# A change to a kernel

A Trainium2 kernel in Tile for eight cores. Each change is traced through the code before it is run; then its result is given, and at the end why.

## The inputs

From the reference program:

~~~python
kernel_name = 'mk_conv_seq_d2_conv_nchw256_r2_6fe9de'
~~~

The reference program's inputs, by name, type and shape, before any split over the cores:

~~~text
x: bfloat16 [8, 128, 32, 32]
L0_conv_norm_w: bfloat16 [128]
L0_conv_norm_b: bfloat16 [128]
L0_conv_wq: bfloat16 [128, 128]
L0_conv_bq: bfloat16 [128]
L0_conv_wk: bfloat16 [128, 128]
L0_conv_bk: bfloat16 [128]
L0_conv_wv: bfloat16 [128, 128]
L0_conv_bv: bfloat16 [128]
L0_conv_wp: bfloat16 [128, 128]
L0_conv_bp: bfloat16 [128]
L1_conv_w1: bfloat16 [49, 32]
L1_conv_b1: bfloat16 [32]
L1_conv_w2: bfloat16 [32, 3]
L1_conv_b2: bfloat16 [3]
L1_conv_wr: bfloat16 [128, 128]
~~~

## The kernel

This version passes the check below. Parts that the changes do not touch are left out, as marked.

~~~python
import numpy as np
import ml_dtypes
from concourse import mybir, bass
from concourse.replica_groups import get_cc_xor_peer_info
NP = 35
NQ = 4
def input_shard_spec():
    return {"x": (("core_a", "core_b", "hbm"), None, None, None)}
def _spectral():
    p = np.arange(NP)
    n = np.arange(32)
    c0 = 1 / np.sqrt(32 * NP)
    ph = 2 * np.pi * (p[:, None] / NP - n[None, :] / 32)
    interior = c0 * np.cos(ph[..., None] * np.arange(-15, 16)).sum(-1)
# ... lines 15 to 19 left out
def _consts():
# ... lines 21 to 23 left out
    half = [(i, j) for i, j in offs if i > 0 or (i == 0 and j >= 0)]
    fi = np.array([i for i, _ in half], float)
    fj = np.array([j for _, j in half], float)
    wt = np.array([1.0 if (i, j) == (0, 0) else 2.0 for i, j in half])
    early, mid, fwdc, fp = {}, {}, {}, {}
    early["ident"] = np.eye(128)
    early["ones"] = np.ones((128, 128))
    early["mean"] = np.full((128, 1), 1 / 128)
    fold = np.zeros((128, 25))
    for k, (i, j) in enumerate(half):
# ... lines 34 to 36 left out
    tok = np.arange(1024)
    tn, tm = tok // 32, tok % 32
    ang = 2 * np.pi * (tn[:, None] * fi[None] + tm[:, None] * fj[None]) / 32
    fe = np.concatenate([
        np.cos(ang) / 32, np.sin(ang) / 32,
        at.T[tn, :] * e[tm][:, None],
        at.T[tm, :] * e[tn][:, None],
    ], axis=1)
    mid["fe"] = fe.reshape(8, 128, 122).transpose(1, 0, 2).reshape(128, 8 * 122)
    a144 = np.zeros((128, 144))
    for j in range(4):
        a144[j * 32:(j + 1) * 32, j * 36:(j + 1) * 36] = at.T
    mid["a144"] = a144
    fwd = np.zeros((128, 108))
    for j in range(3):
        fwd[j * 32:(j + 1) * 32, j * 36:(j + 1) * 36] = at.T
    mid["fwd"] = fwd
    cr = np.zeros((128, 12, 3, 36))
    for q in range(36):
        cr[64:96, q // 3, q % 3, :] = -sn[q] * np.outer(e, sn)
    mid["cr"] = cr.reshape(128, 12 * 108)
    fx = np.zeros((128, 1024))
    fx[0:36] = at[:, tn] * e[tm][None]
    fx[36:72] = at[:, tm] * e[tn][None]
    mid["fx"] = fx
    s2 = sn[:NP] ** 2
    ck = np.zeros((128, 3, 36))
    for t in range(3):
        a = 2 * np.pi * (fi[:, None] * p[None] + fj[:, None] * t) / NP
        ck[0:25, t, :NP] = np.cos(a)
        ck[25:50, t, :NP] = np.sin(a)
        ck[0:25, t, 35] = np.cos(a) @ s2
        ck[25:50, t, 35] = np.sin(a) @ s2
    a = 2 * np.pi * fi[:, None] * p[None] / NP
    ck[50:75, 2, :NP] = np.cos(a)
    ck[75:100, 2, :NP] = np.sin(a)
    mid["ck"] = ck.reshape(128, 108)
    ai = 2 * np.pi * fi[:, None] * p[None] / NP
    aj = 2 * np.pi * fj[:, None] * p[None] / NP
    s35 = sn[:NP][None]
    L = np.zeros((128, 72))
    L[0:25, 0:35], L[25:50, 0:35] = np.cos(ai) * s35, np.sin(ai) * s35
    L[0:25, 36:71], L[25:50, 36:71] = np.cos(aj) * s35, np.sin(aj) * s35
    mid["kl"] = L
    mk = np.zeros((128, 72))
    mk[0:36, 36:72] = 1
    mk[36:72, 0:36] = 1
    mid["mask"] = mk
    rk = np.zeros((128, 85))
    b = 2 * np.pi * fj[:, None] * 3 * np.arange(12)[None] / NP
    rk[0:25, 0:12] = wt[:, None] * np.cos(b)
    rk[25:50, 0:12] = -wt[:, None] * np.sin(b)
    rk[50:75, 11] = wt * (np.cos(aj) @ s2 - 1)
    rk[75:100, 11] = -wt * (np.sin(aj) @ s2)
    rk[0:25, 12] = wt
    R = np.zeros((50, 72))
    R[0:25, 0:35], R[25:50, 0:35] = np.cos(ai) * s35, -np.sin(ai) * s35
    R[0:25, 36:71], R[25:50, 36:71] = np.cos(aj) * s35, -np.sin(aj) * s35
    rk[0:50, 13:85] = np.concatenate([wt, wt])[:, None] * R
    mid["rk"] = rk
    ee = np.zeros((108, 12, 32))
    for q in range(36):
        j = q % 3
        ee[j * 36:(j + 1) * 36, q // 3, :] = -sn[q] * np.outer(sn, e)
    ee[72:108, 11, :] += at
    inv = ee[:, :, :, None] * at[35][None, None, None, :]
    for q in range(NP):
        j = q % 3
        inv[j * 36:(j + 1) * 36, q // 3] += at[:, :, None] * at[q][None, None, :]
    inv[107, 11] = 0
    inv = inv.reshape(108, 12, NQ, 1024 // NQ).transpose(0, 2, 1, 3).reshape(108, 12 * 1024)
    g8 = np.zeros((128, 128))
    for g in range(16):
        g8[g * 8:(g + 1) * 8, g * 8:(g + 1) * 8] = 1 / 8
    fp["g8"] = g8
    G = np.zeros((128, 3))
    for h in range(4):
        G[h * 25:(h + 1) * 25, 0] = -0.25 * (fi ** 2 + fj ** 2)
        G[h * 25:(h + 1) * 25, 1] = 0.25 * (fj ** 2 - fi ** 2)
        G[h * 25:(h + 1) * 25, 2] = 0.25 * 2 * fi * fj
# ... lines 117 to 122 stand in the diff
def _pack(d, dt):
    off, cols, o = {}, [], 0
    for k, v in d.items():
        off[k] = (o, v.shape[1])
        cols.append(v)
        o += v.shape[1]
    return np.ascontiguousarray(np.concatenate(cols, axis=1).astype(dt)), off
def kernel(tc, ins, outs):
    nc = tc.nc
    bf, f32, i32 = mybir.dt.bfloat16, mybir.dt.float32, mybir.dt.int32
    AF, OP = mybir.ActivationFunctionType, mybir.AluOpType
    AX = mybir.AxisListType.X
    ET = mybir.EngineType
    V, A, P, G = nc.vector, nc.scalar, nc.tensor, nc.gpsimd
    out = outs[0]
    S = 128 ** -0.5
    QW = 1024 // NQ
    early, mid, inv, fp = _consts()
    c1, o1 = _pack(early, ml_dtypes.bfloat16)
    c2, o2 = _pack(mid, ml_dtypes.bfloat16)
    cf, of = _pack(fp, np.float32)
    d1 = nc.inline_tensor(c1, name="cst1")
    d2 = nc.inline_tensor(c2, name="cst2")
    d3 = nc.inline_tensor(cf, name="cstf")
    d4 = nc.inline_tensor(np.ascontiguousarray(inv.astype(ml_dtypes.bfloat16)), name="csti")
    with tc.sbuf_pool(name="sb", bufs=1) as sb, tc.psum_pool(name="ps", bufs=1) as ps:
        uid = [0]
# ... lines 150 to 162 stand in the diff
        xsrc = ins["x"][:, :, :, :].rearrange("b c h w -> (b c) (h w)")
        wq, wk, wv, wp, wr = (T([128, 128], name=f"w{i}") for i in range(5))
        t1 = T([128, c1.shape[1]], name="c1")
        tf = T([128, cf.shape[1]], f32, name="cf")
        t2 = T([128, c2.shape[1]], name="c2")
        ti = T([108, 12 * 1024], name="ci")
        junk = T([128, 512], name="junk")
        mrow = T([1, 132], name="mrow")
        vp = T([128, 8, 129], name="vp")
        w1 = T([49, 32], name="w1")
        def C(k):
            if k in o1:
                o, w = o1[k]
                return t1[:, o:o + w]
            o, w = o2[k]
            return t2[:, o:o + w]
        def F(k):
            o, w = of[k]
            return tf[:, o:o + w]
        ident, ones = C("ident"), C("ones")
        def vec(eng, n, dt=bf):
            t = T([128, 1], dt, name=n)
            eng.dma_start(out=t[:], in_=ins[n][:].rearrange("(p o) -> p o", o=1))
            return t
        def warm(n, cols=512, bank=0):
            for _ in range(n):
                P.matmul(B(bank, 0, cols), junk[:, 0:128], junk[:, 0:cols], start=True, stop=True)
        def keep(n):
            for _ in range(n):
                P.matmul(B(3, 256, 512), junk[:, 0:128], junk[:, 0:256], start=False, stop=False, skip_group_check=True)
        order_all = {ET.PE, ET.Activation, ET.DVE, ET.Pool, ET.SP}
        sched = tc.manual_schedule(engines=order_all)
        sched.__enter__()
# ... lines 196 to 206 stand in the diff
        nc.sync.dma_start(out=wp[:], in_=ins["L0_conv_wp"][:, :])
        nc.sync.dma_start(out=wv[:], in_=ins["L0_conv_wv"][:, :])
# ... lines 209 to 285 stand in the diff
        def scores(ih, jp, dg=None):
            for jj in range(2):
                j = 2 * jp + jj
                P.matmul(B(2 * (jp % 2) + jj), x[:, 128 * j:128 * j + 128], h[:, 512 * ih:512 * ih + 512],
# ... lines 290 to 324 stand in the diff
        xe = T([128, 72], name="xe")
        mag = T([128, 25], name="mag")
        sq = T([128, 50], f32, name="sq")
        m2 = T([128, 25], f32, name="m2")
# ... lines 329 to 338 stand in the diff
        def magnitude_b():
            V.tensor_copy(xe[:], B(7, 50, 122))
            A.activation(lm[:], m2[:], AF.Ln, bias=F("tiny"))
# ... lines 342 to 392 stand in the diff
        with tc.If(flag > 0):
            for ih in range(2):
                dg = T([128, 4, 128], name="dg")
                for t in range(4):
                    i0 = 512 * ih + 128 * t
# ... lines 398 to 421 stand in the diff
            P.matmul(B(k)[0:108, :], C("fwd")[0:96, :], Vt[:, 4 * k:4 * k + 4, :].rearrange("p b c -> p (b c)"),
                     start=True, stop=False, skip_group_check=True)
        def fwd_fix(k):
            for b in range(4):
# ... lines 426 to 499 stand in the diff
                            Kf[:, b0:b0 + n].unsqueeze(2).to_broadcast([108, n, 128]), OP.mult)
        def apply_act(b):
            A.activation(Y[:, b, :], B(b // 4, 128 * (b % 4), 128 * (b % 4) + 128)[0:108, :], AF.Copy, scale=Kf[:, b:b + 1])
        xs = T([72, 128], name="xs")
        kas = T([72, 72], name="kas")
# ... lines 505 to 528 stand in the diff
            for arm in tc.SwitchCoreId([ET.Pool, ET.SP]):
# ... lines 530 to 540 stand in the diff
~~~

## The check

Each version is built for the chip and then run in the instruction-level simulator with its race detector on. The run must end, and the outputs must be finite and agree with the reference within bounds. A version can fail by a data race, a semaphore race, a deadlock, NaN or inf, wrong values, a read of memory that it has not written, or a refusal by the build. The simulator fills memory that was never written with NaN and refuses most reads of bytes that still belong to an earlier tile. Tile gives a tile its slot at its first write; tiles of one tag take their slots in the order in which the code first writes them, while other ready work may be reordered; a deadlock over slots is found when the kernel is built.

## Change 1, to the kernel above

~~~diff
--- before.py
+++ after.py
@@ -117,6 +117,8 @@
     fp["g"] = G
     fp["zero1"] = np.zeros((128, 1))
     fp["eps6"] = np.full((128, 1), 1e-6)
+    fp["one"] = np.ones((128, 1))
+    fp["mhalf"] = np.full((128, 1), -0.5)
     fp["eps8"] = np.full((128, 1), 1e-8)
     fp["tiny"] = np.full((128, 1), 2.0 ** -100)
     return early, mid, inv, fp
@@ -150,13 +152,13 @@
         def T(shape, dt=bf, name=None):
             uid[0] += 1
             return sb.tile(shape, dt, name=f"{name or 't'}_{uid[0]}")
-        bank_tiles = [ps.tile([128, 1024], f32, name="p01", offset=0), ps.tile([128, 1024], f32, name="p23", offset=4096)]
-        bank_tiles += [ps.tile([128, 512], f32, name=f"p{k}", offset=2048 * k) for k in range(4, 8)]
+        low = ps.tile([128, 2048], f32, name="p03", offset=0)
+        high = [ps.tile([128, 512], f32, name=f"p{k}", offset=2048 * k) for k in range(4, 8)]
+        pair = [low[:, 0:1024], low[:, 1024:2048]]
         def B(b, c0=0, c1=512):
             if b < 4:
-                o = 512 * (b % 2)
-                return bank_tiles[b // 2][:, o + c0:o + c1]
-            return bank_tiles[b - 2][:, c0:c1]
+                return low[:, 512 * b + c0:512 * b + c1]
+            return high[b - 4][:, c0:c1]
         def Bb(b, c0=0, c1=1024):
             return B(b, c0 // 2, c1 // 2).bitcast(bf)
         x = T([128, 1024], name="x")
@@ -196,11 +198,11 @@
         V.memset(junk[:], 0.0)
         A.preload_act_table_set("natural_log_exp_and_others")
         nc.sync.dma_start(out=x[:, 0:512], in_=xsrc[:, 0:512])
-        nc.sync.dma_start(out=x[:, 512:1024], in_=xsrc[:, 512:1024])
+        A.dma_start(out=x[:, 512:1024], in_=xsrc[:, 512:1024])
+        nc.sync.dma_start(out=wq[:], in_=ins["L0_conv_wq"][:, :])
         A.dma_start(out=wk[:], in_=ins["L0_conv_wk"][:, :])
-        nc.sync.dma_start(out=wq[:], in_=ins["L0_conv_wq"][:, :])
+        nc.sync.dma_start(out=t1[:], in_=d1[:, :])
         A.dma_start(out=tf[:], in_=d3[:, :])
-        nc.sync.dma_start(out=t1[:], in_=d1[:, :])
         nw = vec(G, "L0_conv_norm_w", f32)
         nb = vec(G, "L0_conv_norm_b")
         bq = vec(G, "L0_conv_bq")
@@ -209,77 +211,82 @@
         bv = vec(nc.sync, "L0_conv_bv")
         bp = vec(nc.sync, "L0_conv_bp")
         nc.sync.dma_start(out=wr[:], in_=ins["L1_conv_wr"][:, :])
+        half = T([128, 1], f32, name="half")
+        G.memset(half[:], -0.5)
         G.memset(mrow[:, 32:33], 1.0)
         G.memset(vp[:, :, 128:129], 1.0)
         G.dma_start(out=w1[:], in_=ins["L1_conv_w1"][:, :])
         G.dma_start(out=mrow[:, 0:32], in_=ins["L1_conv_b1"][:].rearrange("(o p) -> o p", o=1))
         G.dma_start(out=mrow[:, 33:129], in_=ins["L1_conv_w2"][:, :].rearrange("(o h) k -> o (h k)", o=1))
         G.dma_start(out=mrow[:, 129:132], in_=ins["L1_conv_b2"][:].rearrange("(o p) -> o p", o=1))
-        G.dma_start(out=t2[:], in_=d2[:, :])
-        for k in range(NQ):
-            G.dma_start(out=ti[:, 12 * QW * k:12 * QW * (k + 1)], in_=d4[:, 12 * QW * k:12 * QW * (k + 1)])
         st = T([128, 12], f32, name="st")
         mv = T([128, 2], f32, name="mv")
         for k in range(2):
             V.bn_stats(st[:, 6 * k:6 * k + 6], x[:, 512 * k:512 * k + 512])
         V.bn_aggr(mv[:], st[:])
         V.scalar_tensor_tensor(mv[:, 1:2], mv[:, 0:1], mv[:, 0:1], mv[:, 1:2], OP.mult, OP.add)
-        warm(6)
+        warm(7)
         P.matmul(B(1, 0, 128), wq[:], wk[:], start=True, stop=True)
         wg = T([128, 128], name="wg")
         wgn = T([128, 128], name="wgn")
         A.copy(wg[:], B(1, 0, 128))
         A.activation(wgn[:], B(1, 0, 128), AF.Copy, scale=nw[:])
+        warm(1)
         xT = T([128, 8, 128], name="xT")
-        for j in range(4):
-            P.transpose(Bb(5, 128 * j, 128 * j + 128), x[:, 128 * j:128 * j + 128], ident)
+        def turn(j0, j1):
+            for j in range(j0, j1):
+                P.transpose(Bb(5, 128 * j, 128 * j + 128), x[:, 128 * j:128 * j + 128], ident)
+        turn(0, 2)
         P.matmul(B(7, 0, 2), F("g8"), mv[:], start=True, stop=True)
-        for j in range(4, 8):
-            P.transpose(Bb(5, 128 * j, 128 * j + 128), x[:, 128 * j:128 * j + 128], ident)
+        wT = T([128, 128], name="wT")
+        wpT = wT[:]
+        P.transpose(Bb(6, 0, 128), wp[:], ident)
+        A.copy(wpT, Bb(6, 0, 128))
+        turn(2, 6)
         P.matmul(B(3, 0, 1), wg[:], nb[:], start=True, stop=False)
         P.matmul(B(3, 0, 1), wk[:], bq[:], start=False, stop=False)
+        P.matmul(B(4, 256, 384), wv[:], wpT, start=True, stop=True)
+        turn(6, 8)
+        warm(2)
         msq = T([128, 1], f32, name="msq")
         V.tensor_scalar(msq[:], B(7, 0, 1), B(7, 0, 1), -1.0, OP.mult, OP.mult)
         veps = T([128, 1], f32, name="veps")
         V.scalar_tensor_tensor(veps[:], msq[:], 1e-6, B(7, 1, 2), OP.add, OP.add)
         nmean = T([128, 1], name="nmean")
         V.tensor_scalar_mul(nmean[:], B(7, 0, 1), -1.0)
-        lnv = T([128, 1], f32, name="lnv")
-        A.activation(lnv[:], veps[:], AF.Ln, bias=F("zero1"))
         rstd = T([128, 1], f32, name="rstd")
-        A.activation(rstd[:], lnv[:], AF.Exp, bias=F("zero1"), scale=-0.5)
-        for k, w in enumerate((wp, wr)):
-            P.transpose(Bb(6, 128 * k, 128 + 128 * k), w[:], ident)
-        wT = T([128, 256], name="wT")
-        A.copy(wT[:], Bb(6, 0, 256))
-        wpT, wrT = wT[:, 0:128], wT[:, 128:256]
-        V.tensor_copy(xT[:, 0:4, :], Bb(5, 0, 512).rearrange("p (j c) -> p j c", j=4))
-        warm(2)
+        G.tensor_tensor(rstd[:], veps[:], half[:], OP.pow)
+        wpv = T([128, 128], name="wpv")
+        A.copy(wpv[:], B(4, 256, 384))
+        wpvn = T([128, 128], name="wpvn")
+        A.activation(wpvn[:], B(4, 256, 384), AF.Copy, scale=nw[:])
         wga = T([128, 128], name="wga")
         V.tensor_scalar_mul(wga[:], wgn[:], rstd[:])
         ga = T([128, 1], f32, name="ga")
         V.tensor_mul(ga[:], rstd[:], nw[:])
+        wpva = T([128, 128], name="wpva")
+        A.activation(wpva[:], wpvn[:], AF.Copy, scale=rstd[:])
+        P.matmul(B(3, 0, 1), wga[:], nmean[:], start=False, stop=True)
         P.matmul(B(2), wga[:], x[:, 0:512], start=True, stop=True)
-        P.matmul(B(3, 0, 1), wga[:], nmean[:], start=False, stop=True)
-        P.matmul(B(4), wga[:], x[:, 512:1024], start=True, stop=True)
+        P.matmul(B(7), wga[:], x[:, 512:1024], start=True, stop=True)
         apb = T([128, 1], f32, name="apb")
         V.tensor_mul(apb[:], B(3, 0, 1), ga[:])
-        gb = T([128, 1], name="gb")
         h = T([128, 1024], name="h")
         V.tensor_scalar(h[:, 0:256], B(2, 0, 256), ga[:], apb[:], OP.mult, OP.add)
         A.activation(h[:, 256:512], B(2, 256, 512), AF.Identity, bias=apb[:], scale=ga[:])
-        P.matmul(B(6, 256, 384), wv[:], wpT, start=True, stop=True)
-        V.scalar_tensor_tensor(gb[:], nmean[:], ga[:], nb[:], OP.mult, OP.add)
-        wpv = T([128, 128], name="wpv")
-        wpva = T([128, 128], name="wpva")
-        V.tensor_copy(wpv[:], B(6, 256, 384))
-        V.tensor_scalar_mul(wpva[:], B(6, 256, 384), ga[:])
-        V.tensor_scalar(h[:, 512:1024], B(4), ga[:], apb[:], OP.mult, OP.add)
-        xT_late = lambda: V.tensor_copy(xT[:, 4:8, :], Bb(5, 512, 1024).rearrange("p (j c) -> p j c", j=4))
+        for k in range(2):
+            for j in range(4):
+                P.matmul(B((6, 4)[k], 128 * j, 128 * j + 128), x[:, 128 * (4 * k + j):128 * (4 * k + j) + 128], wpva[:],
+                         start=True, stop=True)
+            V.tensor_copy(vp[:, 4 * k:4 * k + 4, 0:128], B((6, 4)[k]).rearrange("p (j c) -> p j c", j=4))
+        V.tensor_scalar(h[:, 512:1024], B(7), ga[:], apb[:], OP.mult, OP.add)
+        G.dma_start(out=t2[:], in_=d2[:, :])
+        for k in range(NQ):
+            G.dma_start(out=ti[:, 12 * QW * k:12 * QW * (k + 1)], in_=d4[:, 12 * QW * k:12 * QW * (k + 1)])
         rr = T([128, 8], f32, name="rr")
         s_ = [T([128, 128], name=f"s{i}") for i in range(8)]
         E = [[T([128, 2, 512], name=f"E{ih}_{jp}") for jp in range(4)] for ih in range(2)]
-        withx = (True, True, True, True, True, True, False, False)
+        withx = (True, True, True, True, True, False, True, True)
         fe = C("fe")
         def av_ap(i, n=129):
             return B(4 + i // 3, (i % 3) * 129, (i % 3) * 129 + n)
@@ -290,35 +297,34 @@
                          start=True, stop=(dg is None))
                 if dg is not None:
                     P.matmul(B(2 * (jp % 2) + jj), ones, dg[:].rearrange("p t c -> p (t c)"), start=False, stop=True)
-            A.activation(E[ih][jp][:], bank_tiles[jp % 2][:].rearrange("p (j i) -> p j i", j=2), AF.Exp, bias=F("zero1"), scale=S)
-        def values(ih, jp):
-            turns = [(jj, t) for jj in range(2) for t in range(4)] if jp < 3 else [(jj, t) for t in range(4) for jj in range(2)]
+            src = pair[jp % 2].rearrange("p (j i) -> p j i", j=2)
+            for i0, i1 in ((0, 512),) if (ih, jp) != (1, 3) else ((256, 512), (0, 256)):
+                A.activation(E[ih][jp][:, :, i0:i1], src[:, :, i0:i1], AF.Exp, bias=F("zero1"), scale=S)
+        def values(ih, jp, ts=(0, 1, 2, 3)):
+            turns = [(jj, t) for t in ts for jj in range(2)]
             for jj, t in turns:
                 i = 4 * ih + t
                 first = jp == 0 and jj == 0 and i in (0, 3, 6)
                 P.matmul(av_ap(i), E[ih][jp][:, jj, 128 * t:128 * t + 128], vp[:, 2 * jp + jj, :],
                          start=first, stop=(jp == 3 and jj == 1), skip_group_check=True)
-        def normalize(ih):
-            spans = ((0, 3), (3, 1)) if ih == 0 else ((4, 2), (6, 2))
-            for i0, n in spans:
-                o = (i0 % 3) * 129
-                V.reciprocal(rr[:, i0:i0 + n], B(4 + i0 // 3, o, o + 129 * n).rearrange("p (k c) -> p k c", c=129)[:, :, 128])
-            for i in range(4 * ih, 4 * ih + 4):
+        def normalize(tiles):
+            for i in tiles:
                 if withx[i]:
                     V.scalar_tensor_tensor(s_[i][:], av_ap(i, 128), rr[:, i:i + 1], xT[:, i, :], OP.mult, OP.add)
                 else:
                     A.activation(s_[i][:], av_ap(i, 128), AF.Copy, scale=rr[:, i:i + 1])
+        def inverse_sums(i0, n):
+            o = (i0 % 3) * 129
+            V.reciprocal(rr[:, i0:i0 + n], B(4 + i0 // 3, o, o + 129 * n).rearrange("p (k c) -> p k c", c=129)[:, :, 128])
         def pieces(i):
             return [s_[i][:]] + ([] if withx[i] else [xT[:, i, :]])
-        def centre(ih):
-            if ih == 1:
-                for i in range(4, 8):
-                    if not withx[i]:
-                        P.matmul(B(7, 0, 122), xT[:, i, :], fe[:, 122 * i:122 * i + 122], start=False, stop=False)
-            for i in (range(4) if ih == 0 else (4, 6, 5, 7)):
-                P.matmul(B(7, 0, 122), s_[i][:], fe[:, 122 * i:122 * i + 122], start=(i == 0), stop=(i == 7))
-        U = T([128, 36, 32], name="U")
-        Uf = U[:].rearrange("c q n -> c (q n)")
+        def centre(tiles):
+            for i in tiles:
+                if not withx[i]:
+                    P.matmul(B(7, 0, 122), xT[:, i, :], fe[:, 122 * i:122 * i + 122], start=False, stop=False)
+            for n, i in enumerate(tiles):
+                P.matmul(B(7, 0, 122), s_[i][:], fe[:, 122 * i:122 * i + 122], start=(i == 0), stop=(i == 5))
+        U = [T([128, 12, 32], name=f"U{k}") for k in range(3)]
         Vt = T([96, 12, 128], name="Vt")
         Kf = T([108, 12], f32, name="Kf")
         tx = T([72, 128], name="tx")
@@ -329,10 +335,10 @@
         lm = T([128, 25], f32, name="lm")
         def along_w():
             for i in range(8):
-                ap = B(i // 3, (i % 3) * 144, (i % 3) * 144 + 144)
+                ap = B(i // 2, (i % 2) * 144, (i % 2) * 144 + 144)
                 pc = pieces(i)
                 for k, src in enumerate(pc):
-                    P.matmul(ap, src, C("a144"), start=(i % 3 == 0 and k == 0), stop=(k == len(pc) - 1), skip_group_check=True)
+                    P.matmul(ap, src, C("a144"), start=(i % 2 == 0 and k == 0), stop=(k == len(pc) - 1), skip_group_check=True)
         def magnitude_a():
             A.activation(sq[:], B(7, 0, 50), AF.Square, bias=F("zero1"))
             V.tensor_add(m2[:], sq[:, 0:25], sq[:, 25:50])
@@ -342,51 +348,56 @@
             A.activation(mag[:], lm[:], AF.Exp, bias=F("zero1"), scale=0.5)
         scores(0, 0)
         scores(0, 1)
-        bias_bc = T([128, 128], name="bias")
+        gb = T([128, 1], name="gb")
+        V.scalar_tensor_tensor(gb[:], nmean[:], ga[:], nb[:], OP.mult, OP.add)
+        scores(0, 2)
+        values(0, 0)
         for k, (b, w) in enumerate(((gb[:], wpv[:]), (bv[:], wpT), (bp[:], ident))):
             P.matmul(B(7, 128, 256), b.to_broadcast([128, 128]), w, start=(k == 0), stop=(k == 2))
+        bias_bc = T([128, 128], name="bias")
         V.tensor_copy(bias_bc[:], B(7, 128, 256))
-        xT_late()
-        for k in range(2):
-            for j in range(4):
-                P.matmul(B(5 - k, 128 * j, 128 * j + 128),
-                         x[:, 128 * (4 * k + j):128 * (4 * k + j) + 128], wpva[:], start=True, stop=True)
-            V.tensor_tensor(vp[:, 4 * k:4 * k + 4, 0:128], B(5 - k).rearrange("p (j c) -> p j c", j=4),
-                            bias_bc[:].unsqueeze(1).to_broadcast([128, 4, 128]), OP.add)
-        scores(0, 2)
-        values(0, 0)
+        V.tensor_tensor(xT[:], Bb(5).rearrange("p (j c) -> p j c", j=8), bias_bc[:].unsqueeze(1).to_broadcast([128, 8, 128]), OP.add)
         scores(0, 3)
         values(0, 1)
+        wrT = T([128, 128], name="wrT")
+        P.transpose(Bb(7, 896, 1024), wr[:], ident)
+        V.tensor_copy(wrT[:], Bb(7, 896, 1024))
+        wrT = wrT[:]
+        scores(1, 0)
+        values(0, 2)
         w1f = T([25, 32], name="w1f")
         P.matmul(B(7, 384, 416)[0:25, :], C("fold")[0:49, :], w1[:], start=True, stop=True)
         V.tensor_copy(w1f[:], B(7, 384, 416)[0:25, :])
         w2b = T([100, 33, 3], f32, name="w2b")
         P.matmul(B(7, 256, 355)[0:100, :], ones[0:1, 0:100], mrow[:, 33:132], start=True, stop=True)
         V.tensor_copy(w2b[:].rearrange("p h k -> p (h k)"), B(7, 256, 355)[0:100, :])
-        scores(1, 0)
-        values(0, 2)
         scores(1, 1)
         values(0, 3)
-        normalize(0)
+        inverse_sums(0, 3)
+        inverse_sums(3, 1)
+        normalize((3, 0, 1, 2))
         scores(1, 2)
         values(1, 0)
-        centre(0)
         scores(1, 3)
         values(1, 1)
+        centre((0, 1, 2, 3))
         values(1, 2)
-        values(1, 3)
-        normalize(1)
-        centre(1)
+        values(1, 3, (2, 3))
+        inverse_sums(6, 2)
+        normalize((6, 7))
+        values(1, 3, (0, 1))
+        inverse_sums(4, 2)
+        normalize((4, 5))
+        centre((6, 7, 4, 5))
         wide = T([128, 8], f32, name="wide")
         V.tensor_scalar(wide[:], rr[:], 1e-30, None, OP.is_lt)
         bad = T([128, 8], name="bad")
-        V.scalar_tensor_tensor(bad[:], rr[:], 1e30, wide[:], OP.is_gt, OP.add)
-        P.matmul(B(3, 64, 72)[0:1, :], ones[:, 0:1], bad[:], start=True, stop=True)
+        nbad = T([128, 1], f32, name="nbad")
+        V.scalar_tensor_tensor(bad[:], rr[:], 1e30, wide[:], OP.is_gt, OP.add, accum_out=nbad[:])
+        P.matmul(B(6, 448, 449)[0:1, :], nbad[:], F("one")[:], start=True, stop=True)
         flag_t = T([1, 8], i32, name="flag")
-        nbad = T([1, 1], f32, name="nbad")
+        V.tensor_copy(flag_t[:, 0:1], B(6, 448, 449)[0:1, :])
         magnitude_a()
-        V.tensor_reduce(nbad[:], B(3, 64, 72)[0:1, :], AX, OP.add)
-        V.tensor_copy(flag_t[:, 0:1], nbad[:])
         along_w()
         magnitude_b()
         flag = nc.values_load(flag_t[0:1, 0:1], engines=[ET.PE, ET.Activation, ET.DVE], min_val=0, max_val=2048)
@@ -398,24 +409,30 @@
                     for k in range(2):
                         P.matmul(B(2 * (t % 2) + k), h[:, i0:i0 + 128], x[:, 512 * k:512 * k + 512], start=True, stop=True)
                     m1 = T([128, 1], f32, name="m1")
-                    V.tensor_reduce(m1[:], bank_tiles[t % 2][:], AX, OP.max, negate=True)
+                    V.tensor_reduce(m1[:], pair[t % 2], AX, OP.max, negate=True)
                     V.tensor_scalar_mul(dg[:, t, :], ident, m1[:])
                 for jp in range(4):
                     scores(ih, jp, dg)
                     values(ih, jp)
-                normalize(ih)
-                centre(ih)
+                if ih == 0:
+                    inverse_sums(0, 3)
+                    inverse_sums(3, 1)
+                else:
+                    inverse_sums(4, 2)
+                    inverse_sums(6, 2)
+                normalize(range(4 * ih, 4 * ih + 4))
+                centre((0, 1, 2, 3) if ih == 0 else (4, 6, 7, 5))
             along_w()
             magnitude_a()
             magnitude_b()
-        def u_evac(eng, b):
-            nt = 3 if b < 2 else 2
-            src = B(b, 0, 144 * nt).rearrange("c (n q) -> c q n", q=36)
-            eng(U[:, :, 12 * b:12 * b + 4 * nt], src)
+        def u_evac(eng, k):
+            src = low[:].rearrange("c (b x) -> c b x", b=4)[:, :, 0:288].rearrange("c b (n q) -> c q b n", q=36)[:, 12 * k:12 * k + 12]
+            eng(U[k][:].rearrange("c q (b n) -> c q b n", b=4), src)
         def v_mm(k):
             for b in range(4):
                 blk = 4 * k + b
-                P.matmul(B(4 + k, 128 * b, 128 * b + 128)[0:96, :], Uf[:, 96 * blk:96 * blk + 96], wrT, start=True, stop=True)
+                P.matmul(B(4 + k, 128 * b, 128 * b + 128)[0:96, :], U[k][:, 3 * b:3 * b + 3, :].rearrange("c q n -> c (q n)"), wrT,
+                         start=True, stop=True)
         def v_evac(eng, k):
             eng(Vt[:, 4 * k:4 * k + 4, :].rearrange("p b c -> p (b c)"), B(4 + k)[0:96, :])
         def fwd(k):
@@ -426,74 +443,73 @@
                 blk = 4 * k + b
                 P.matmul(B(k, 128 * b, 128 * b + 128)[0:108, :], C("cr")[0:96, 108 * blk:108 * blk + 108], Vt[:, 11, :],
                          start=False, stop=(b == 3), skip_group_check=True)
+        RB = (3, 5)
         def residual(i):
-            ap = B(4 + i // 4, 128 * (i % 4), 128 * (i % 4) + 128)
-            P.matmul(ap, s_[i][:], ident, start=(i % 4 == 0), stop=False, skip_group_check=True)
-            if not withx[i]:
-                P.matmul(ap, ident, x[:, 128 * i:128 * i + 128], start=False, stop=False, skip_group_check=True)
+            ap = B(RB[i // 4], 128 * (i % 4), 128 * (i % 4) + 128)
+            for k, src in enumerate(pieces(i)):
+                P.matmul(ap, src, ident, start=(i % 4 == 0 and k == 0), stop=False, skip_group_check=True)
         g = F("g")[0:100, :]
         z1, e8 = F("zero1")[0:100, :], F("eps8")[0:100, :]
+        u_evac(A.copy, 2)
+        P.matmul(B(7, 0, 1)[0:25, :], mag[:], C("mean"), start=True, stop=True)
+        cen = T([25, 100], name="cen")
+        V.tensor_copy(cen[:], B(7, 0, 1)[0:25, :].to_broadcast([25, 100]))
+        u_evac(V.tensor_copy, 1)
         u_evac(A.copy, 0)
-        u_evac(V.tensor_copy, 1)
-        P.matmul(B(3, 0, 1)[0:25, :], mag[:], C("mean"), start=True, stop=True)
-        cen = T([25, 100], name="cen")
-        V.tensor_copy(cen[:], B(3, 0, 1)[0:25, :].to_broadcast([25, 100]))
-        P.matmul(B(3, 2, 35)[0:100, :], ones[0:1, 0:100], mrow[:, 0:33], start=True, stop=False, skip_group_check=True)
-        P.matmul(B(3, 2, 34)[0:100, :], cen[:], w1f[:], start=False, stop=True, skip_group_check=True)
-        u_evac(A.copy, 2)
-        v_mm(2)
-        v_mm(0)
-        v_mm(1)
+        P.matmul(B(7, 2, 35)[0:100, :], ones[0:1, 0:100], mrow[:, 0:33], start=True, stop=False, skip_group_check=True)
+        P.matmul(B(7, 2, 34)[0:100, :], cen[:], w1f[:], start=False, stop=True, skip_group_check=True)
+        for i in range(4):
+            residual(i)
         hw = T([100, 3, 33], f32, name="hw")
-        V.scalar_tensor_tensor(hw[:], B(3, 2, 35)[0:100, :].unsqueeze(1).to_broadcast([100, 3, 33]), 0.0,
+        V.scalar_tensor_tensor(hw[:], B(7, 2, 35)[0:100, :].unsqueeze(1).to_broadcast([100, 3, 33]), 0.0,
                                w2b[:].rearrange("p h k -> p k h"), OP.max, OP.mult)
         pr = T([100, 3], f32, name="pr")
         V.tensor_reduce(pr[:], hw[:], AX, OP.add)
-        v_evac(A.copy, 2)
+        v_mm(2)
+        v_mm(1)
+        v_mm(0)
         s2 = T([100, 2], f32, name="s2")
-        V.tensor_mul(s2[:], pr[:, 0:2], pr[:, 0:2])
         r2 = T([100, 1], f32, name="r2")
-        V.tensor_add(r2[:], s2[:, 0:1], s2[:, 1:2])
+        V.scalar_tensor_tensor(s2[:], pr[:, 0:2], 1.0, pr[:, 0:2], OP.mult, OP.mult, accum_out=r2[:])
         r2g = T([100, 1], f32, name="r2g")
         V.scalar_tensor_tensor(r2g[:], r2[:], 0.0, r2[:], OP.is_equal, OP.add)
+        rin = T([100, 1], f32, name="rin")
+        G.tensor_tensor(rin[:], r2g[:], F("mhalf")[0:100, :], OP.pow)
         p1g = T([100, 1], f32, name="p1g")
         V.scalar_tensor_tensor(p1g[:], r2[:], 0.0, pr[:, 1:2], OP.is_equal, OP.add)
-        la = T([100, 4], f32, name="la")
+        la = T([100, 3], f32, name="la")
         A.activation(la[:, 0:1], pr[:, 2:3], AF.Exp, bias=z1)
         A.activation(la[:, 1:2], pr[:, 2:3], AF.Exp, bias=z1, scale=-2.0)
         A.activation(la[:, 2:3], la[:, 0:1], AF.Square, bias=e8)
-        A.activation(la[:, 3:4], r2g[:], AF.Ln, bias=z1)
+        v_evac(A.copy, 2)
         u1 = T([100, 2], f32, name="u1")
         V.tensor_mul(u1[:, 0:1], p1g[:], g[:, 1:2])
         V.scalar_tensor_tensor(u1[:, 1:2], pr[:, 0:1], g[:, 2:3], u1[:, 0:1], OP.mult, OP.add)
-        rin = T([100, 1], f32, name="rin")
-        A.activation(rin[:], la[:, 3:4], AF.Exp, bias=z1, scale=-0.5)
         sd = T([100, 2], f32, name="sd")
         V.tensor_scalar(sd[:, 0:1], la[:, 1:2], la[:, 2:3], g[:, 0:1], OP.add, OP.mult)
         V.scalar_tensor_tensor(sd[:, 1:2], la[:, 1:2], la[:, 2:3], u1[:, 1:2], OP.subtract, OP.mult)
-        v_evac(V.tensor_copy, 0)
+        v_evac(V.tensor_copy, 1)
         kern = T([100, 1], f32, name="kern")
         A.activation(kern[:], rin[:], AF.Exp, bias=sd[:, 0:1], scale=sd[:, 1:2])
-        v_evac(A.copy, 1)
+        v_evac(A.copy, 0)
         rk = T([100, 85], name="rk")
         V.tensor_scalar_mul(rk[:], C("rk")[0:100, :], kern[:])
+        P.matmul(B(7, 256, 384)[0:72, :], xe[:], wrT, start=True, stop=True)
         fwd(2)
         fwd_fix(2)
-        fwd(0)
+        for i in range(4, 8):
+            residual(i)
         pk = B(7, 128, 256)
         P.matmul(pk[0:108, 12:13], ones[0:100, 0:108], rk[:, 12:13], start=True, stop=True)
         P.matmul(pk[0:108, 0:12], C("ck")[0:100, :], rk[:, 0:12], start=True, stop=True)
         P.matmul(pk[0:72, 16:88], C("kl")[0:50, :], rk[0:50, 13:85], start=True, stop=True)
+        fwd(1)
+        fwd(0)
         fwd_fix(0)
+        fwd_fix(1)
         rs = T([108, 1], f32, name="rs")
         V.tensor_scalar(rs[:], pk[0:108, 12:13], 1e-8, None, OP.add)
-        V.reciprocal(rs[:], rs[:])
-        V.tensor_scalar_mul(Kf[:], pk[0:108, 0:12], rs[:])
-        fwd(1)
-        fwd_fix(1)
-        P.matmul(B(7, 256, 384)[0:72, :], xe[:], wrT, start=True, stop=True)
-        for i in range(8):
-            residual(i)
+        V.tensor_scalar(Kf[:], pk[0:108, 0:12], rs[:], None, OP.divide)
         Y = T([108, 12, 128], name="Y")
         def apply_dve(b0, n):
             V.tensor_tensor(Y[:, b0:b0 + n, :], B(b0 // 4, 128 * (b0 % 4), 128 * (b0 % 4 + n))[0:108, :].rearrange("p (b c) -> p b c", b=n),
@@ -505,24 +521,30 @@
         for b in (8, 9, 10, 11):
             apply_act(b)
         apply_dve(0, 4)
-        V.scalar_tensor_tensor(kas[:], pk[0:72, 16:88], rs[0:72, :], C("mask")[0:72, :], OP.mult, OP.mult)
+        apply_dve(4, 4)
+        V.scalar_tensor_tensor(kas[:], pk[0:72, 16:88], rs[0:72, :], C("mask")[0:72, :], OP.divide, OP.mult)
         A.copy(xs[:], B(7, 256, 384)[0:72, :])
-        apply_dve(4, 4)
         y = [T([128, QW], name=f"y{k}") for k in range(NQ)]
         ev = [T([128, 8, QW], name=f"ev{k}") for k in range(NQ)]
         own = out[0, :, :, :].rearrange("c h w -> c (h w)")
         others = out[1:8, :, :, :].rearrange("b c h w -> c b (h w)")
         order = [8, 9, 0, 1, 10, 2, 3, 11, 4, 5, 6, 7]
-        for k in range(NQ):
+        turns = (0, 2, 1, 3)
+        for n, k in enumerate(turns):
             c0 = QW * k
-            py = B(4 + c0 // 512, c0 % 512, c0 % 512 + QW)
-            for n, b in enumerate(order):
-                if k == 0 and n == 8:
-                    P.matmul(B(7, 384, 512)[0:72, :], kas[:], xs[:], start=True, stop=True)
-                    A.copy(tx[:], B(7, 384, 512)[0:72, :])
+            py = B(RB[c0 // 512], c0 % 512, c0 % 512 + QW)
+            for b in order:
                 P.matmul(py, Y[:, b, :], ti[:, 12 * c0 + QW * b:12 * c0 + QW * (b + 1)], start=False, stop=False, skip_group_check=True)
-            P.matmul(py, tx[:], C("fx")[0:72, c0:c0 + QW], start=False, stop=True, skip_group_check=True)
-            (A.copy if k % 2 == 0 else V.tensor_copy)(y[k][:], py)
+            if n == 0:
+                P.matmul(B(7, 384, 512)[0:72, :], kas[:], xs[:], start=True, stop=True)
+                A.copy(tx[:], B(7, 384, 512)[0:72, :])
+                P.matmul(B(RB[1]), tx[:], C("fx")[0:72, 512:1024], start=False, stop=False, skip_group_check=True)
+                P.matmul(B(RB[0]), tx[:], C("fx")[0:72, 0:512], start=False, stop=False, skip_group_check=True)
+            if n < 3:
+                (A.copy if n % 2 == 0 else V.tensor_copy)(y[k][:], py)
+            else:
+                A.copy(y[k][:, 0:QW // 2], py[:, 0:QW // 2])
+                V.tensor_copy(y[k][:, QW // 2:], py[:, QW // 2:])
             A.dma_start(out=own[:, c0:c0 + QW], in_=y[k][:])
         sched.__exit__(None, None, None)
         with tc.collective(replica_groups=[list(range(8))], shared_outs=[e[:] for e in ev], sems=NQ) as cc:
@@ -530,11 +552,11 @@
                 r = arm.logical % 8
                 if r == 0:
                     cc.wait_entry_barrier(synchronizes=[e[:] for e in ev])
-                    for k in range(NQ):
+                    for k in turns:
                         cc.wait_inc(cc.sems[k], 3 * 16 + 4 * 8, acquire=[ev[k][:]])
                         nc.sync.dma_start(out=others[:, :, QW * k:QW * (k + 1)], in_=ev[k][:, 1:8, :])
                 else:
                     info = get_cc_xor_peer_info(arm.logical, r, node_id_4=arm.node_id_4)
-                    for k in range(NQ):
+                    for k in turns:
                         cc.remote_dma(ev[k][:, r, :], y[k][:], remote_sem=cc.sems[k], pid=info.peer_pid,
                                       routing_id=info.peer_routing_id, dma_engine_mask=info.peer_dma_mask)
~~~

### Trace

1. The hunks in order.
 - Constants: `fp["one"]` and `fp["mhalf"]` join the fp32 pack.
 - PSUM: one tile `low` covers banks 0-3, four tiles `high` cover banks 4-7, and `pair` gives two 1024-column halves.
 - Loads: queues are reshuffled; `t2` and `ti` load later on Pool.
 - Prologue: `half` is added, and `turn` writes transposes to bank 5. `wp`'s transpose goes to bank 6, `wv·wpT` to bank 4, `rstd` is a Pool `pow`, the second score product moves to bank 7, and `vp` is built through banks 6 and 4.
 - `withx`, `scores`, `values`, `normalize`, `inverse_sums`, `centre` and `U` are rewritten.
 - `along_w` puts two tiles in each of banks 0-3.
 - Main sequence: the bias and the single `xT` evacuation move after `values(0, 0)`; `wrT` goes through bank 7 and the flag through bank 6.
 - Tail: `u_evac` splits by q, residuals use `RB = (3, 5)`, divides replace reciprocals, and the output order is `(0, 2, 1, 3)`.

2. New constants. `F("one")` is read as [128,1] and `F("mhalf")[0:100, :]` as [100,1]. Both ride in `tf`, loaded by `A.dma_start(out=tf[:], in_=d3[:, :])`. `half` is filled by `G.memset(half[:], -0.5)` before Pool reads it. Closed.

3. Bank arithmetic. For b = 0, 1, 3, `low[:, 512 * b + c0:512 * b + c1]` starts at columns 0, 512, 1536, which is bytes 0, 2048, 6144. Banks 4-7 use `high[b - 4]`. The total is 16 KiB, with no overlap. `pair[1]` is columns 1024-2047, banks 2-3, matching `2 * (jp % 2) + jj` for jp odd. Closed.

4. Pool work. `G.tensor_tensor(rstd[:], veps[:], half[:], OP.pow)` has three SBUF operands, so the Trainium skill's rule that GpSimd cannot touch PSUM is met. The same holds for `rin`, whose `r2g` has zeros raised to 1. Whether Pool takes `pow` the Trainium skill does not say; nothing printed refutes it.

5. `vp`. For k=0 four matmuls fill bank 6 columns 0-511, then `V.tensor_copy(vp[:, 0:4, 0:128], ...)`. For k=1 bank 4 is used. Bank 6 held the `wp` transpose, already copied to `wT`; bank 4 columns 256-383 held `wpv`, read twice by ScalarE. Tile orders these by tile history. `vp` no longer contains the bias, which is instead added to `xT`; since the softmax weights sum to one, the total is the same. The algebra closes.

6. `xT`. Writers of bank 5: `P.transpose(Bb(5, 128 * j, 128 * j + 128), ...)` for j = 0..7. In fp32 columns tile j is 64j to 64j+63: j=0 is 0-63, j=1 is 64-127, j=2 is 128-191, j=7 is 448-511. The bank is full. The only evacuation is now `V.tensor_tensor(xT[:], Bb(5).rearrange(...), bias_bc..., OP.add)`. Does anything else write bank 5 before that line?

7. Listing the main sequence: `scores(0, 0)`, `scores(0, 1)`, `gb`, `scores(0, 2)`, `values(0, 0)`, three bias matmuls in bank 7, `bias_bc`, then the `xT` line. Scores stay in banks 0-3. `values(0, 0)` writes `av_ap(i)` for i = 0..3, and `av_ap` returns `B(4 + i // 3, (i % 3) * 129, ...)`. i=0, 1, 2 land in bank 4 columns 0-128, 129-257, 258-386. i=3 lands in bank 5 columns 0-128. At jj=0, t=3, `first` is true, so this matmul overwrites; at jj=1 it accumulates. So 129 fp32 columns of bank 5 are replaced before the evacuation is issued.

8. Can order rescue it? All engines are in `manual_schedule`, and Tile derives dependencies from the order of the code. The read of `Bb(5)` follows the write by `values(0, 0)`, so Tile makes VectorE wait for the matmul: ordered, no race, but the transposes are gone. In the old code `xT[:, 0:4, :]` was copied in the prologue and `xT_late()` ran before `values(0, 0)`. That evacuation ahead of the write is what was removed. The slow path cannot restore `xT`; it only reuses it.

9. What is read? fp32 columns 0-128 seen as bf16 are elements 0-257: all of `xT` tiles 0 and 1, and two elements of tile 2. Each fp32 accumulator becomes two bf16 values. The upper half is a plausible number; the lower half is the low 16 mantissa bits, whose bits 14-7 act as exponent. Sums over 128 products of exponentials with `vp` fill those bits almost at random. About 1 in 256 has an all-ones exponent; 128 x 129 low halves give roughly 64 inf or NaN patterns, and many others of size 1e30 and up.

10. Propagation. `withx[0]` and `withx[1]` are True, so `normalize((3, 0, 1, 2))` adds `xT[:, 0, :]` into `s_[0]`. `centre` multiplies `s_[0]` by `fe` and sums over 128 tokens, so non-finite values would reach bank 7, then `mag` and `cen`; through `along_w`, `U` and `Vt` they would reach every output. `rr` uses only `av_ap` column 128, so the flag stays low.

11. Remaining places, briefly. `u_evac`: 288 = 8 x 36, [128, 12, 4, 8] into `U[k]` [128, 12, 32]; rows are 8b+n, matching `along_w`'s 2 tiles x 4 rows per bank. `residual(0)` starts bank 3 after all three `u_evac` reads; `residual(4)` starts bank 5 after `v_evac(V.tensor_copy, 1)`. `nbad` in bank 6 column 448 lies past av columns 0-257, after those groups end. `turns` is the same on sender and receiver, and `cc.sems[k]` remains indexed by k.

12. Weighing. The overwrite of bank 5 before `xT` is taken is certain on every schedule. It is ordered by Tile, so no race is expected, and the bytes were written through the same tile, so no refusal as a read of unwritten memory is expected. Random low halves taken as bf16 should make NaN or inf; merely finite wrong values would need all the low halves to avoid an all-ones exponent, which is improbable. A refusal of `pow` remains only a possibility. The forecast is a non-finite result.

Verdict before the run: it produces NaN or inf (chance of passing: 4 in 100).

### Result

The version produced NaN or inf.

~~~text
concourse.bass_interp.WorkerFailure: Worker process crashed during simulation: 1 (exit code 1), 2 (exit code 1), 3 (exit code 1), 4 (exit code 1), 5 (exit code 1), 6 (exit code 1), 7 (exit code 1), 8 (exit code 1)
Worker 1 raised bass_rust.NonfiniteError: p5_102 has 57 nan elements, 0.043487548828125%
(The other workers' errors are in this exception's `raised`, and on stderr.)
~~~

## Trying a fix

Step 7 found this fault. The message's `p5_102` is bank 5; its 57 NaN are 0.043487548828125% of 128 x 1024 bf16 elements, the `Bb(5)` view read by the `xT` line. A repair must finish that read before `values(0, 0)` reuses the bank.

~~~diff
--- before.py
+++ after.py
@@ -352,5 +352,4 @@
         V.scalar_tensor_tensor(gb[:], nmean[:], ga[:], nb[:], OP.mult, OP.add)
         scores(0, 2)
-        values(0, 0)
         for k, (b, w) in enumerate(((gb[:], wpv[:]), (bv[:], wpT), (bp[:], ident))):
             P.matmul(B(7, 128, 256), b.to_broadcast([128, 128]), w, start=(k == 0), stop=(k == 2))
@@ -358,4 +357,5 @@
         V.tensor_copy(bias_bc[:], B(7, 128, 256))
         V.tensor_tensor(xT[:], Bb(5).rearrange("p (j c) -> p j c", j=8), bias_bc[:].unsqueeze(1).to_broadcast([128, 8, 128]), OP.add)
+        values(0, 0)
         scores(0, 3)
         values(0, 1)
~~~

The eight transposes now stay in bank 5 until `xT` has taken them. The bias needs bank 7, whose `h` read comes earlier in the code, and nothing it needs comes from `values(0, 0)`, so no waiting cycle arises. `values(0, 0)` still precedes `values(0, 1)` and keeps its start flags. What remains is a hidden fault in the tail, for instance in `accum_out`, the Pool `pow` or the output sums without a final stop; none is evident. Chance of passing: 83 in 100.

The patched version stopped with an error in the simulator.

~~~text
concourse.bass_interp.WorkerFailure: Worker process crashed during simulation: 1 (exit code 1), 2 (exit code 1), 3 (exit code 1), 4 (exit code 1), 5 (exit code 1), 6 (exit code 1), 7 (exit code 1), 8 (exit code 1)
Worker 1 raised NotImplementedError: DVE TensorScalarPtr wait:S[DVE_88]>=80 out=[dt.float32@Kf_59_250_set:[[12, 108], [1, 12]]] in=[dt.float32@p7_104_set+128:[[512, 108], [1, 12]], dt.float32@rs_98_679_set:[[1, 108], [1, 1]]] op0=AluOpType.divide reverse0=False op1=AluOpType.bypass reverse1=False apply_transpose=False is_tensor_scalar_addr=False is_scalar_tensor_tensor=False is_tensor_tensor_scan=False negate_second_output=False  update:S[DVE_88]++1 layer=timed_kernel: divide has no VectorE implementation on trn2 (neuron-cc rejects it); use GpSimd
(The other workers' errors are in this exception's `raised`, and on stderr.)
~~~

### A second try, on top of the first

The first fault is gone: the run passes the `xT` read, and another fault that it hid now shows. Worker 1 stops at the instruction that writes `Kf` as [108, 12] from `p7_104` at column 128 and the [108, 1] scalar `rs_98`, with op0 divide; the message says that VectorE has no divide on trn2. That is `V.tensor_scalar(Kf[:], ..., OP.divide)`, which change 1 put in place of a reciprocal and a multiply. The `kas` line makes the same slip with `OP.divide` on `pk[0:72, 16:88]`. The message names GpSimd, but the Trainium skill's PSUM page bars GpSimd from PSUM, and both dividends lie in bank 7. A repair must invert the 108 sums in `rs` once on VectorE and multiply by them in both places, as the code did before the change.

~~~diff
--- before.py
+++ after.py
@@ -510,5 +510,6 @@
         rs = T([108, 1], f32, name="rs")
         V.tensor_scalar(rs[:], pk[0:108, 12:13], 1e-8, None, OP.add)
-        V.tensor_scalar(Kf[:], pk[0:108, 0:12], rs[:], None, OP.divide)
+        V.reciprocal(rs[:], rs[:])
+        V.tensor_scalar_mul(Kf[:], pk[0:108, 0:12], rs[:])
         Y = T([108, 12, 128], name="Y")
         def apply_dve(b0, n):
@@ -523,5 +524,5 @@
         apply_dve(0, 4)
         apply_dve(4, 4)
-        V.scalar_tensor_tensor(kas[:], pk[0:72, 16:88], rs[0:72, :], C("mask")[0:72, :], OP.divide, OP.mult)
+        V.scalar_tensor_tensor(kas[:], pk[0:72, 16:88], rs[0:72, :], C("mask")[0:72, :], OP.mult, OP.mult)
         A.copy(xs[:], B(7, 256, 384)[0:72, :])
         y = [T([128, QW], name=f"y{k}") for k in range(NQ)]
~~~

Both divides become the multiplies that the passing kernel used, and `rs` holds the inverse before either reads it. No tile, bank or semaphore is added, and no other printed `OP.divide` remains; both `OP.pow` uses are on Pool. The part after `Kf` has not been run: the sums in banks 3 and 5 are read with no final stop, and the outputs leave in the order 0, 2, 1, 3. Wrong values from an earlier line could also show only at the end. Chance of passing: 84 in 100.

The patched version passed the check.

The run confirms both mends together, not on a chip. They cure the faults, giving up `values(0, 0)` ahead of the bias and `xT` work, and the two divides. Two claims are too strong. "A repair must finish that read before `values(0, 0)`": copying `Bb(5)` to SBUF there would let the bias wait. "A repair must invert the 108 sums" on VectorE: `rs` lies in SBUF, so Pool could invert it with a `pow` to the -1, as `rstd` uses one to the -0.5. Neither was tried. The first try's "none is evident" was false too: both `OP.divide` lines stand in the printed diff of change 1.

## Why change 1 failed

The deciding rule comes from the code: columns of a bank that are still to be read must be read before a later line writes over them. Code order makes Tile hold the read behind the write, which orders the two but does not keep the transposes. The earlier kernel copied `xT[:, 0:4, :]` in the prologue and called `xT_late()` before bank 5 was reused.

The second rule comes from the message: the `divide` operation has no VectorE implementation on trn2. `V.reciprocal` with a multiply kept `Kf` and `kas` clear of it before the change.

On a chip the same ordered overwrite puts attention sums where the transposes were, so the result is harmed (not run).

The trace in hindsight. The forecast was right. Step 7 decided it, with i = 3 in bank 5 columns 0-128 ahead of the `xT` read; step 9's estimate of roughly 64 recounts as 128 x 129 / 256 = 64.5, against 57 reported NaN. Step 9's "sums over 128 products" is short: `values(0, 0)` adds jj = 0 and jj = 1, so each sum holds 256. Step 10's path to every output was not run, since the message already names the PSUM bank. Step 4 left Pool `pow` open: the build took it, and the patched version passes with both uses. Step 5's moved bias also stands in the patched version. The trace named no second fault: step 1 lists the divides that replace reciprocals, and no later step asks whether VectorE has one. The first fault hid it, because the first run stopped before `Kf`.

To carry over. When a PSUM evacuation is moved later in a kernel that places banks by hand, list every writer of that bank between the old and new place, computing the bank from helpers such as `av_ap`. When an operation is replaced, check also that the engine has the new one: here the check's build let both divides through, and only the simulator stopped at the first.
